# A change to a kernel

A Trainium2 kernel in Tile for eight cores. Each change is traced through the code before it is run; then its result is given, and at the end why.

## The inputs

From the reference program:

~~~python
kernel_name = 'mk_flamingo_gated_d1_seqx_r2_091c78'
~~~

The reference program's inputs, by name, type and shape, before any split over the cores:

~~~text
x: bfloat16 [16, 256, 512]
ctx_1024: bfloat16 [16, 256, 512]
g_xattn: bfloat16 [1]
g_ffn: bfloat16 [1]
L0_xattn_Wq: bfloat16 [512, 512]
L0_xattn_Wk: bfloat16 [512, 512]
L0_xattn_Wv: bfloat16 [512, 512]
L0_xattn_Wo: bfloat16 [512, 512]
L0_xattn_bo: bfloat16 [512]
L0_ffn_router_w: bfloat16 [512, 8]
L0_ffn_w_gate: bfloat16 [8, 512, 256]
L0_ffn_w_up: bfloat16 [8, 512, 256]
L0_ffn_w_down: bfloat16 [8, 256, 512]
L0_ffn_ws_gate: bfloat16 [512, 512]
L0_ffn_ws_up: bfloat16 [512, 512]
L0_ffn_ws_down: bfloat16 [512, 512]
~~~

## The kernel

This version passes the check below.

~~~python
from concourse import mybir, bass
from concourse.masks import make_identity
BF = mybir.dt.bfloat16
F32 = mybir.dt.float32
AF = mybir.ActivationFunctionType
ALU = mybir.AluOpType
AX = mybir.AxisListType
SCALE = float(1.0 / (32.0 ** 0.5))
NEG = -1.0e30
def input_shard_spec():
    cores = ("core_a", "core_b", "hbm")
    return {"x": (cores, None, None), "ctx_1024": (cores, None, None)}
def kernel(tc, ins, outs):
    nc = tc.nc
    x, ctx, out = ins["x"], ins["ctx_1024"], outs[0]
    from contextlib import ExitStack
    with ExitStack() as st:
        sb = st.enter_context(tc.sbuf_pool(name="sb", bufs=1))
        wk = st.enter_context(tc.sbuf_pool(name="wk", bufs=2))
        ps = st.enter_context(tc.psum_pool(name="ps", bufs=1))
        def bank(dtype=F32, shape=None, tag="m", bufs=2, name="m"):
            return ps.tile(shape or [128, 512], dtype, tag=tag, bufs=bufs, name=name)
        every = []
        PE = mybir.EngineType.PE
        warm = sb.tile([128, 512], BF, name="warm")
        nc.vector.memset(warm[:], 0.0)
        half = sb.tile([128, 4], F32, name="half")
        nc.vector.memset(half[:], -0.5)
        tdum = sb.tile([128, 1], F32, name="tdum")
        nc.scalar.activation(out=tdum[:], in_=half[:, 0:1], func=AF.Exp)
        ident = sb.tile([128, 128], BF, name="ident")
        make_identity(nc, ident[:])
        maskU = sb.tile([128, 2, 128], BF, name="maskU")
        nc.gpsimd.memset(maskU[:], 0.0)
        nc.gpsimd.affine_select(
            out=maskU[:], in_=maskU[:], pattern=[[0, 2], [-1, 128]], compare_op=ALU.is_ge,
            fill=NEG, base=0, channel_multiplier=1,
        )
        xs = sb.tile([128, 4, 512], BF, name="xs")
        cT = [sb.tile([128, 4, 256], BF, name=f"cT{b}") for b in range(2)]
        xv = x.rearrange("b (t p) d -> p (b t) d", p=128)
        wkq = sb.tile([128, 8, 512], BF, name="wkq", tag="big0")
        wvo = sb.tile([128, 8, 512], BF, name="wvo", tag="big1")
        wT = {"k": wkq[:, 0:4, :], "q": wkq[:, 4:8, :], "v": wvo[:, 0:4, :], "o": wvo[:, 4:8, :]}
        wraw = {"q": sb.tile([128, 4, 512], BF, name="wraw", tag="cw0")[:]}
        gx = sb.tile([128, 2], BF, name="gx")
        bo = sb.tile([128, 512], BF, name="bo")
        rw = sb.tile([128, 4, 8], BF, name="rw")
        wsg = sb.tile([128, 4, 512], BF, name="wsg")
        wsu = sb.tile([128, 4, 512], BF, name="wsu")
        wsd = sb.tile([128, 4, 512], BF, name="wsd")
        cflat = ctx.rearrange("b t d -> (b t) d")
        qv = ins["L0_xattn_Wq"].rearrange("(a p) d -> p a d", p=128)
        nc.sync.dma_start_transpose(out=cT[0][:], in_=cflat[0:256, :])
        nc.scalar.dma_start(out=xs[:, 0:2, :], in_=xv[:, 0:2, :])
        nc.sync.dma_start_transpose(out=wT["k"], in_=ins["L0_xattn_Wk"][:, :])
        nc.scalar.dma_start(out=wraw["q"][:, 0:2, :], in_=qv[:, 0:2, :])
        nc.scalar.dma_start(out=wraw["q"][:, 2:4, :], in_=qv[:, 2:4, :])
        nc.sync.dma_start_transpose(out=wT["v"], in_=ins["L0_xattn_Wv"][:, :])
        nc.scalar.dma_start(out=xs[:, 2:4, :], in_=xv[:, 2:4, :])
        nc.sync.dma_start_transpose(out=cT[1][:], in_=cflat[256:512, :])
        nc.sync.dma_start_transpose(out=wT["o"], in_=ins["L0_xattn_Wo"][:, :])
        nc.gpsimd.dma_start(out=gx[:, 0:1], in_=ins["g_xattn"].rearrange("(a o) -> a o", a=1).broadcast_to([128, 1]))
        nc.gpsimd.dma_start(out=gx[:, 1:2], in_=ins["g_ffn"].rearrange("(a o) -> a o", a=1).broadcast_to([128, 1]))
        nc.gpsimd.dma_start(out=rw[:], in_=ins["L0_ffn_router_w"].rearrange("(a p) e -> p a e", p=128))
        nc.gpsimd.dma_start(out=bo[:], in_=ins["L0_xattn_bo"].rearrange("(a o) -> a o", a=1).broadcast_to([128, 512]))
        nc.sync.dma_start(out=wsg[:], in_=ins["L0_ffn_ws_gate"].rearrange("(a p) f -> p a f", p=128))
        nc.sync.dma_start(out=wsu[:], in_=ins["L0_ffn_ws_up"].rearrange("(a p) f -> p a f", p=128))
        wg, wu, wd = [], [], []
        for e in range(8):
            g = sb.tile([128, 4, 256], BF, name=f"wg{e}")
            u = sb.tile([128, 4, 256], BF, name=f"wu{e}")
            nc.sync.dma_start(out=g[:], in_=ins["L0_ffn_w_gate"][e].rearrange("(a p) f -> p a f", p=128))
            nc.sync.dma_start(out=u[:], in_=ins["L0_ffn_w_up"][e].rearrange("(a p) f -> p a f", p=128))
            wg.append(g)
            wu.append(u)
        nc.sync.dma_start(out=wsd[:], in_=ins["L0_ffn_ws_down"].rearrange("(a p) f -> p a f", p=128))
        for e in range(8):
            d = sb.tile([128, 2, 512], BF, name=f"wd{e}")
            nc.sync.dma_start(out=d[:], in_=ins["L0_ffn_w_down"][e].rearrange("(a p) d -> p a d", p=128))
            wd.append(d)
        def evac(out_ap, in_ap, eng):
            if eng == "a":
                nc.scalar.copy(out=out_ap, in_=in_ap)
            else:
                nc.vector.tensor_copy(out=out_ap, in_=in_ap)
        def ln_stats(src, nt, name):
            mv = sb.tile([128, nt, 2], F32, name=f"mv{name}")
            for t in range(nt):
                bs = wk.tile([128, 6], F32, name="bs")
                nc.vector.bn_stats(out=bs[:], in_=src[:, t, :])
                nc.vector.bn_aggr(out=mv[:, t, :], in_=bs[:])
            rs = sb.tile([128, nt], F32, name=f"rs{name}")
            nc.vector.tensor_scalar(out=rs[:], in0=mv[:, :, 1], scalar1=1e-5, scalar2=None, op0=ALU.add)
            nc.gpsimd.tensor_tensor(out=rs[:], in0=rs[:], in1=half[:, 0:nt], op=ALU.pow)
            return mv, rs
        def ln_norm(src, nt, st_, dst):
            mv, rs = st_
            for t in range(nt):
                nc.vector.tensor_scalar(
                    out=dst[:, t, :], in0=src[:, t, :], scalar1=mv[:, t, 0:1], scalar2=rs[:, t : t + 1],
                    op0=ALU.subtract, op1=ALU.mult,
                )
        def transpose_tok(src, dst, eng, tag="m"):
            pt = bank(BF, [128, 4, 256], tag=tag)
            for kd in range(4):
                for t in range(2):
                    nc.tensor.transpose(pt[:, kd, t * 128 : (t + 1) * 128], src[:, t, kd * 128 : (kd + 1) * 128], ident[:])
            for q in range(2):
                evac(dst[q][:], pt[:, 2 * q : 2 * q + 2, :], eng[q])
        def transpose_w(n, half_, tag, eng):
            pt = bank(BF, [128, 4, 256], tag=tag)
            for kd in range(4):
                for o in range(2):
                    nc.tensor.transpose(
                        pt[:, kd, o * 128 : (o + 1) * 128], wraw[n][:, 2 * half_ + o, kd * 128 : (kd + 1) * 128], ident[:]
                    )
            dst = wT[n][:, :, half_ * 256 : (half_ + 1) * 256]
            if eng == "b":
                evac(dst[:, 0:2, :], pt[:, 0:2, :], "v")
                evac(dst[:, 2:4, :], pt[:, 2:4, :], "a")
            else:
                evac(dst, pt[:], eng)
            yield 530
        qT = [sb.tile([128, 4, 256], BF, name=f"qT{b}") for b in range(2)]
        kT = [sb.tile([128, 4, 256], BF, name=f"kT{b}") for b in range(2)]
        xT = [[sb.tile([128, 2, 256], BF, name=f"xT{b}_{q}") for q in range(2)] for b in range(2)]
        vA = [sb.tile([128, 2, 16, 33], BF, name=f"vA{b}") for b in range(2)]
        xn = sb.tile([128, 4, 512], BF, name="xn", tag="cw1")
        for b in range(2):
            nc.gpsimd.memset(vA[b][:, :, :, 32:33], 1.0)
        def proj_T(n, b, hp, eng, tag="m"):
            dst = kT[b] if n == "k" else qT[b]
            p = bank(F32, [128, 2, 256], tag=tag)
            for o2 in range(2):
                og = hp * 2 + o2
                for kd in range(4):
                    nc.tensor.matmul(
                        p[:, o2, :], lhsT=wT[n][:, kd, og * 128 : (og + 1) * 128], rhs=cT[b][:, kd, :] if n == "k" else xT[b][kd // 2][:, kd % 2, :],
                        start=(kd == 0), stop=(kd == 3),
                    )
                if o2 == 0:
                    yield 525
            dv = dst[:, hp * 2 : hp * 2 + 2, :]
            if n == "k":
                evac(dv, p[:], eng)
            elif eng == "a":
                nc.scalar.mul(out=dv, in_=p[:], mul=SCALE)
            else:
                nc.vector.tensor_scalar(out=dv, in0=p[:], scalar1=SCALE, scalar2=None, op0=ALU.mult)
            yield 525
        def proj_v(b, t, eng, tag="m", h0=0, nh=16):
            p = bank(F32, [128, nh * 32], tag=tag)
            for kd in range(4):
                nc.tensor.matmul(
                    p[:], lhsT=cT[b][:, kd, t * 128 : (t + 1) * 128], rhs=wT["v"][:, kd, h0 * 32 : (h0 + nh) * 32],
                    start=(kd == 0), stop=(kd == 3),
                )
                if kd == 1:
                    yield 33 * nh
            evac(vA[b][:, t, h0 : h0 + nh, 0:32], p[:].rearrange("p (h d) -> p h d", h=nh), eng)
            yield 33 * nh
        def run(g):
            for _ in g:
                pass
        ysb = [sb.tile([128, 2, 512], BF, name=f"ysb{b}") for b in range(2)]
        def att_S(u):
            b, og, hf = u["id"]
            rs = (2 * hf, 2 * hf + 1)
            S = ps.tile([128, 2, 512], F32, tag="s", bufs=2, name="s")
            for i, r in enumerate(rs):
                nc.tensor.matmul(
                    S[:, i, :].rearrange("p (a k) -> p a k", a=4)[:, 0:3:2, :], lhsT=ident[:], rhs=maskU[:],
                    start=True, stop=False, skip_group_check=True,
                )
            for i, r in enumerate(rs):
                sl = slice(32 * r, 32 * r + 32)
                nc.tensor.matmul(
                    S[:, i, 0:128], lhsT=qT[b][sl, og, 0:128], rhs=kT[b][sl, og, 0:128],
                    start=False, stop=True, tile_position=(32 * r, 0), skip_group_check=True,
                )
            for i, r in enumerate(rs):
                sl = slice(32 * r, 32 * r + 32)
                nc.tensor.matmul(
                    S[:, i, 128:384], lhsT=qT[b][sl, og, 128:256], rhs=kT[b][sl, og, 0:256],
                    start=False, stop=True, tile_position=(32 * r, 0), skip_group_check=True,
                )
            m0 = wk.tile([128, 2], F32, name="m0", bufs=3)
            m1 = wk.tile([128, 2], F32, name="m1", bufs=3)
            nc.vector.tensor_reduce(out=m0[:], in_=S[:, :, 0:128], axis=AX.X, op=ALU.max, negate=True)
            nc.vector.tensor_reduce(out=m1[:], in_=S[:, :, 128:384], axis=AX.X, op=ALU.max, negate=True)
            E_ = wk.tile([128, 2, 384], BF, name="E_", bufs=3)
            for i in range(2):
                nc.scalar.activation(out=E_[:, i, 0:128], in_=S[:, i, 0:128], func=AF.Exp, bias=m0[:, i : i + 1])
            for i in range(2):
                nc.scalar.activation(out=E_[:, i, 128:384], in_=S[:, i, 128:384], func=AF.Exp, bias=m1[:, i : i + 1])
            u["E"] = E_
        def att_T(u, eng):
            pp = bank(BF, [128, 2, 384], tag="a")
            for i in range(2):
                for k3 in range(3):
                    nc.tensor.transpose(pp[:, i, k3 * 128 : (k3 + 1) * 128], u["E"][:, i, k3 * 128 : (k3 + 1) * 128], ident[:])
            u["P"] = wk.tile([128, 2, 384], BF, name="P", bufs=3)
            evac(u["P"][:], pp[:], eng)
        def att_V(u):
            b, og, hf = u["id"]
            P = u["P"]
            Y = bank(F32, [128, 2, 2, 33], tag="a")
            for i in range(2):
                h = og * 4 + 2 * hf + i
                nc.tensor.matmul(Y[:, 0, i, :], lhsT=P[:, i, 0:128], rhs=vA[b][:, 0, h, :], start=True, stop=True)
                nc.tensor.matmul(Y[:, 1, i, :], lhsT=P[:, i, 128:256], rhs=vA[b][:, 0, h, :], start=True, stop=False)
                nc.tensor.matmul(Y[:, 1, i, :], lhsT=P[:, i, 256:384], rhs=vA[b][:, 1, h, :], start=False, stop=True)
            rc = wk.tile([128, 2, 2, 1], F32, name="rc", bufs=3)
            nc.vector.reciprocal(out=rc[:], in_=Y[:, :, :, 32:33])
            nc.vector.tensor_tensor(
                out=ysb[b][:, :, (og * 4 + 2 * hf) * 32 : (og * 4 + 2 * hf + 2) * 32].rearrange("p a (h d) -> p a h d", h=2),
                in0=Y[:, :, :, 0:32], in1=rc[:].broadcast_to([128, 2, 2, 32]), op=ALU.mult,
            )
        tg = sb.tile([128, 2], F32, name="tg")
        xb = sb.tile([128, 4, 512], F32, name="xb", tag="big2")
        tgbo = sb.tile([128, 512], F32, name="tgbo")
        yT = [[sb.tile([128, 2, 256], BF, name=f"yT{b}_{q}") for q in range(2)] for b in range(2)]
        x2 = [sb.tile([128, 2, 512], F32, name=f"x2_{b}") for b in range(2)]
        x2n = [sb.tile([128, 2, 512], BF, name=f"x2n{b}") for b in range(2)]
        x2T = [[sb.tile([128, 2, 256], BF, name=f"x2T{b}_{q}") for q in range(2)] for b in range(2)]
        wbc = [None, None]
        def post_steps(b):
            keep = {}
            def s0():
                transpose_tok(ysb[b], yT[b], "va", tag="ma"[b])
            def s1(t):
                p = bank(tag="ma"[b])
                for kd in range(4):
                    nc.tensor.matmul(
                        p[:], lhsT=yT[b][kd // 2][:, kd % 2, t * 128 : (t + 1) * 128], rhs=wT["o"][:, kd, :],
                        start=(kd == 0), stop=(kd == 3),
                    )
                nc.vector.scalar_tensor_tensor(
                    out=x2[b][:, t, :], in0=p[:], scalar=tg[:, 0:1], in1=xb[:, 2 * b + t, :], op0=ALU.mult, op1=ALU.add
                )
                if t == 1:
                    keep["ln"] = ln_stats(x2[b], 2, f"f{b}")
            def s1b():
                ln_norm(x2[b], 2, keep["ln"], x2n[b])
            def s2():
                transpose_tok(x2n[b], x2T[b], "va", tag="ma"[b])
            wts = sb.tile([128, 2, 8], BF, name=f"wts{b}")
            def s3():
                lp = bank(F32, [128, 2, 8], tag="a")
                for t in range(2):
                    for kd in range(4):
                        nc.tensor.matmul(
                            lp[:, t, :], lhsT=x2T[b][kd // 2][:, kd % 2, t * 128 : (t + 1) * 128], rhs=rw[:, kd, :],
                            start=(kd == 0), stop=(kd == 3),
                        )
                lg = sb.tile([128, 2, 8], F32, name=f"lg{b}")
                nc.vector.tensor_copy(out=lg[:], in_=lp[:])
                srt = sb.tile([128, 2, 8], F32, name=f"srt{b}")
                ew = sb.tile([128, 2, 8], F32, name=f"ew{b}")
                sm = sb.tile([128, 2], F32, name=f"sm{b}")
                for t in range(2):
                    nc.vector.max(out=srt[:, t, :], in_=lg[:, t, :])
                nm = sb.tile([128, 2], F32, name=f"nm{b}")
                nc.vector.tensor_scalar(out=nm[:], in0=srt[:, :, 0], scalar1=-1.0, scalar2=None, op0=ALU.mult)
                for t in range(2):
                    nc.scalar.activation(
                        out=ew[:, t, :], in_=lg[:, t, :], func=AF.Exp, bias=nm[:, t : t + 1], accum_out=sm[:, t : t + 1]
                    )
                keep.update(lg=lg, srt=srt, ew=ew, sm=sm)
            def s3b():
                lg, srt, ew, sm = keep["lg"], keep["srt"], keep["ew"], keep["sm"]
                rsm = sb.tile([128, 2], F32, name=f"rsm{b}")
                nc.vector.reciprocal(out=rsm[:], in_=sm[:])
                for t in range(2):
                    nc.vector.scalar_tensor_tensor(
                        out=ew[:, t, :], in0=lg[:, t, :], scalar=srt[:, t, 5:6], in1=ew[:, t, :], op0=ALU.is_ge, op1=ALU.mult
                    )
                    nc.vector.tensor_scalar(
                        out=wts[:, t, :], in0=ew[:, t, :], scalar1=rsm[:, t : t + 1], scalar2=None, op0=ALU.mult
                    )
                wbc[b] = sb.tile([128, 8, 256], BF, name=f"wbc{b}", tag=f"cw{b}")
            def s4(ep):
                p = bank(F32, [128, 2, 256], tag="a")
                for e2 in range(2):
                    for t in range(2):
                        nc.tensor.matmul(
                            p[:, e2, t * 128 : (t + 1) * 128],
                            lhsT=wts[:, t, ep * 2 + e2 : ep * 2 + e2 + 1].broadcast_to([128, 128]), rhs=ident[:],
                            start=True, stop=True,
                        )
                evac(wbc[b][:, ep * 2 : ep * 2 + 2, :], p[:], "va"[ep % 2])
            return s0, s1, s1b, s2, s3, s3b, s4
        hs = [sb.tile([128, 20, 256], BF, name=f"hs{b}", tag=f"big{3 + b}") for b in range(2)]
        def glu(b, k, tanh, own, pool_scale):
            wg_, wu_, f0, dst, e = (wsg, wsu, 256 * k, 2 * k, None) if k < 2 else (wg[k - 2], wu[k - 2], 0, 2 * k, k - 2)
            if own:
                g = bank(F32, [128, 2, 256])[:]
                u = bank(F32, [128, 2, 256])[:]
            else:
                gu = ps.tile([128, 2, 2, 256], F32, tag="s", bufs=2, name="s")
                g, u = gu[:, 0], gu[:, 1]
            def mm(w_, o, ft):
                fs = slice(f0 + ft * 128, f0 + (ft + 1) * 128)
                for kd in range(4):
                    nc.tensor.matmul(o[:, ft, :], lhsT=w_[:, kd, fs], rhs=x2T[b][kd // 2][:, kd % 2, :], start=(kd == 0), stop=(kd == 3))
            s = wk.tile([128, 2, 256], BF, name="s_act", bufs=3)
            def act():
                if tanh:
                    th = wk.tile([128, 2, 256], F32, name="th", bufs=2)
                    nc.scalar.activation(out=th[:], in_=g, func=AF.Tanh, scale=0.5)
                    return th
                nc.scalar.activation(out=s[:], in_=g, func=AF.Silu)
            mm(wg_, g, 0)
            yield 525
            mm(wg_, g, 1)
            if own:
                th = act()
            yield 525
            mm(wu_, u, 0)
            yield 525
            mm(wu_, u, 1)
            if not own:
                th = act()
            if tanh:
                nc.vector.scalar_tensor_tensor(out=s[:], in0=th[:], scalar=1.0, in1=g, op0=ALU.add, op1=ALU.mult)
            sc = 0.5
            h = hs[b][:, dst : dst + 2, :] if e is None else wk.tile([128, 2, 256], BF, name="h", bufs=3)[:]
            if tanh:
                nc.vector.scalar_tensor_tensor(out=h, in0=u, scalar=sc, in1=s[:], op0=ALU.mult, op1=ALU.mult)
            else:
                nc.vector.tensor_tensor(out=h, in0=u, in1=s[:], op=ALU.mult)
            if e is not None:
                for ft in range(2):
                    (nc.gpsimd if pool_scale else nc.vector).tensor_tensor(
                        out=hs[b][:, dst + ft, :], in0=h[:, ft, :], in1=wbc[b][:, e, :], op=ALU.mult
                    )
            yield 525
        oc = [sb.tile([128, 512], BF, name=f"oc{i}") for i in range(4)]
        def down(b, t, cols=(0, 512)):
            c0, c1 = cols
            p = bank(F32, [128, c1 - c0])
            ts_ = slice(t * 128, (t + 1) * 128)
            for j in range(20):
                rhs = wsd[:, j, c0:c1] if j < 4 else wd[(j - 4) // 2][:, (j - 4) % 2, c0:c1]
                nc.tensor.matmul(p[:], lhsT=hs[b][:, j, ts_], rhs=rhs, start=(j == 0), stop=(j == 19))
                if j % 2 == 1 and j < 19:
                    yield 525
            nc.vector.scalar_tensor_tensor(
                out=oc[2 * b + t][:, c0:c1], in0=p[:], scalar=tg[:, 1:2], in1=x2[b][:, t, c0:c1], op0=ALU.mult, op1=ALU.add
            )
            yield 525
        def chain(*gs):
            for g in gs:
                yield from g
        def call(f, *a):
            f(*a)
            yield 500
        def pump(g, ns):
            while ns > 0:
                got = next(g, None)
                if got is None:
                    return
                ns -= got
        ET = mybir.EngineType
        mctx = tc.manual_schedule(engines={ET.PE, ET.DVE, ET.Activation, ET.Pool})
        mctx.__enter__()
        wps = bank(tag="a")
        def heat(n):
            for _ in range(n):
                nc.tensor.matmul(wps[:], lhsT=warm[:, 0:128], rhs=warm[:], start=True, stop=True)
        heat(9)
        ln0 = ln_stats(xs[:, 0:2, :], 2, "1a")
        run(transpose_w("q", 0, "m", "a"))
        heat(3)
        ln_norm(xs[:, 0:2, :], 2, ln0, xn[:, 0:2, :])
        run(transpose_w("q", 1, "m", "a"))
        run(proj_T("k", 0, 0, "a"))
        transpose_tok(xn[:, 0:2, :], xT[0], "va", tag="a")
        run(proj_T("k", 0, 1, "a"))
        run(proj_T("q", 0, 0, "v"))
        units = [{"id": (b, og, hf)} for b in range(2) for og in range(4) for hf in range(2)]
        att_S(units[0])
        run(proj_v(0, 0, "a"))
        att_S(units[1])
        run(proj_v(0, 1, "a"))
        fill = chain(
            proj_T("q", 0, 1, "a"), proj_T("k", 1, 0, "a"),
            call(transpose_tok, xn[:, 2:4, :], xT[1], "va"), proj_T("q", 1, 0, "a"),
            proj_v(1, 0, "a"), proj_v(1, 1, "a"),
        )
        fill2 = chain(proj_T("k", 1, 1, "a"), proj_T("q", 1, 1, "a"))
        p0 = post_steps(0)
        p1 = post_steps(1)
        moe0 = chain(*[glu(0, k, k < 7, k < 4, True) for k in range(10)])
        for i in range(17):
            if i < 16:
                att_T(units[i], "v" if i < 8 else "a")
            if i == 1:
                ln_norm(xs[:, 2:4, :], 2, ln1, xn[:, 2:4, :])
            if i + 2 < 16:
                if i + 2 == 8:
                    run(fill)
                if i + 2 == 12:
                    run(fill2)
                att_S(units[i + 2])
            if i < 7:
                pump(fill, 500)
            elif i == 9:
                p0[0]()
                pump(fill2, 1050)
            elif i == 10:
                p0[1](0)
                p0[1](1)
            elif i == 12:
                p0[3]()
            elif i >= 13:
                pump(moe0, 1000)
            if i == 7 or i == 8:
                pump(fill2, 1050)
            if i > 0:
                att_V(units[i - 1])
            if i == 0:
                ln1 = ln_stats(xs[:, 2:4, :], 2, "1b")
                nc.scalar.activation(out=tg[:], in_=gx[:], func=AF.Tanh)
                nc.gpsimd.tensor_scalar(out=tgbo[:], in0=bo[:], scalar1=tg[:, 0:1], scalar2=None, op0=ALU.mult)
                for t in range(4):
                    nc.gpsimd.tensor_tensor(out=xb[:, t, :], in0=xs[:, t, :], in1=tgbo[:], op=ALU.add)
            if i < 7:
                pump(fill, 500)
            elif i == 11:
                p0[2]()
            elif i == 13:
                p0[4]()
            elif i == 14:
                p0[5]()
                pump(moe0, 500)
            elif i >= 15:
                pump(moe0, 1000)
                p0[6](2 * (i - 15))
                p0[6](2 * (i - 15) + 1)
        pump(moe0, 1050)
        p1[0]()
        pump(moe0, 1050)
        p1[1](0)
        p1[1](1)
        pump(moe0, 3150)
        p1[2]()
        pump(moe0, 1050)
        p1[3]()
        pump(moe0, 1050)
        p1[4]()
        pump(moe0, 1050)
        p1[5]()
        pump(moe0, 1050)
        for ep in range(4):
            p1[6](ep)
            pump(moe0, 500)
        run(moe0)
        moe1 = chain(*[glu(1, k, False, False, False) for k in range(10)])
        pump(moe1, 4200)
        run(down(0, 0))
        run(down(0, 1))
        run(moe1)
        run(down(1, 0))
        run(down(1, 1))
        mctx.__exit__(None, None, None)
        ov = out.rearrange("(r b) (t p) d -> b t p r d", b=2, t=2)
        for c in range(4):
            every.append(sb.tile([128, 8, 512], BF, name=f"ev{c}", tag=f"big{c}"))
        for c in range(4):
            with tc.collective(replica_groups=[list(range(8))], shared_outs=[every[c][:]], sems=1) as cc:
                inc = cc.remote_dma_broadcast_einops(
                    every[c][:], oc[c][:], remote_sem=cc.sems[0], repeat="R p f -> S p R f"
                )
                cc.wait_inc(cc.sems[0], inc, acquire=[every[c][:]])
            nc.sync.dma_start(out=ov[c // 2, c % 2], in_=every[c][:])
~~~

## The check

Each version is built for the chip and then run in the instruction-level simulator with its race detector on. The run must end, and the outputs must be finite and agree with the reference within bounds. A version can fail by a data race, a semaphore race, a deadlock, NaN or inf, wrong values, a read of memory that it has not written, or a refusal by the build. The simulator fills memory that was never written with NaN and refuses most reads of bytes that still belong to an earlier tile. Tile gives a tile its slot at its first write; tiles of one tag take their slots in the order in which the code first writes them, while other ready work may be reordered; a deadlock over slots is found when the kernel is built. The race detector takes semaphore waits and drains, with what follows from them, as order. Queue order serves between TensorE's matmuls and transposes, except in the row-tile case below; on another engine it does not order a compute instruction's write after an earlier compute instruction's read, whatever the distance. It also counts as data races, when nothing orders them, two engines on one PSUM bank and 32-partition quadrant, reads included; two matmuls from different row tiles of one tiling mode into one bank and quadrant; and two Pool instructions in which different Q7 cores both read or both write the same 16 partitions, the cores being counted from each operand's start partition. A wait on an engine's compute instruction covers its earlier compute instructions. Most reads of SBUF or PSUM bytes last written under another tensor's name are refused, padding included.

## Change 1, to the kernel above

~~~diff
--- before.py
+++ after.py
@@ -1,4 +1,5 @@
 from concourse import mybir, bass
+from concourse.libnrt import PhysicalAddress, get_dma_mask_from_physical, logical_to_physical_core_id
 from concourse.masks import make_identity
 BF = mybir.dt.bfloat16
 F32 = mybir.dt.float32
@@ -337,6 +338,7 @@
                     )
             yield 525
         oc = [sb.tile([128, 512], BF, name=f"oc{i}") for i in range(4)]
+        every.extend(sb.tile([128, 7, 512], BF, name=f"ev{c}", tag=f"big{c}") for c in range(3))
         def down(b, t, cols=(0, 512)):
             c0, c1 = cols
             p = bank(F32, [128, c1 - c0])
@@ -459,19 +461,43 @@
         run(moe0)
         moe1 = chain(*[glu(1, k, False, False, False) for k in range(10)])
         pump(moe1, 4200)
-        run(down(0, 0))
-        run(down(0, 1))
-        run(moe1)
-        run(down(1, 0))
-        run(down(1, 1))
+        ov = out.rearrange("(r b) (t p) d -> b t p r d", b=2, t=2)
+        every.append(sb.tile([128, 7, 512], BF, name="ev3", tag="ev3"))
+        with tc.collective(replica_groups=[list(range(8))], shared_outs=[e[:] for e in every], sems=4) as cc:
+            def phys(arm, rank):
+                first = arm.logical - arm.logical % 8
+                return logical_to_physical_core_id(first + rank, arm.node_id_4, trn_type="TRN2")
+            def ship(k, pieces):
+                for c, c0, c1 in pieces:
+                    nc.sync.dma_start(out=ov[c // 2, c % 2][:, 0, c0:c1], in_=oc[c][:, c0:c1])
+                dsts = [every[c][:] for c, _, _ in pieces]
+                for arm in tc.SwitchCoreId([ET.Pool, ET.SP], n=256):
+                    rank = arm.logical % 8
+                    root = phys(arm, 0)
+                    if rank == 0:
+                        cc.wait_entry_barrier(synchronizes=dsts)
+                        total = sum(
+                            bin(get_dma_mask_from_physical(phys(arm, r), root)).count("1") for r in range(1, 8)
+                        )
+                        cc.wait_inc(cc.sems[k], total * len(pieces), acquire=dsts)
+                        for c, c0, c1 in pieces:
+                            nc.sync.dma_start(out=ov[c // 2, c % 2][:, 1:8, c0:c1], in_=every[c][:, :, c0:c1])
+                    else:
+                        pa = PhysicalAddress.from_phys(root, node_id=arm.node_id_4)
+                        for c, c0, c1 in pieces:
+                            cc.remote_dma(
+                                every[c][:, rank - 1, c0:c1], oc[c][:, c0:c1], remote_sem=cc.sems[k],
+                                pid=pa.pnc, routing_id=pa.rid,
+                                dma_engine_mask=get_dma_mask_from_physical(int(arm.pa.phys), root),
+                            )
+            run(down(0, 0))
+            run(down(0, 1))
+            ship(0, [(0, 0, 512), (1, 0, 512)])
+            run(moe1)
+            run(down(1, 0))
+            ship(1, [(2, 0, 512)])
+            run(down(1, 1, (0, 256)))
+            ship(2, [(3, 0, 256)])
+            run(down(1, 1, (256, 512)))
+            ship(3, [(3, 256, 512)])
         mctx.__exit__(None, None, None)
-        ov = out.rearrange("(r b) (t p) d -> b t p r d", b=2, t=2)
-        for c in range(4):
-            every.append(sb.tile([128, 8, 512], BF, name=f"ev{c}", tag=f"big{c}"))
-        for c in range(4):
-            with tc.collective(replica_groups=[list(range(8))], shared_outs=[every[c][:]], sems=1) as cc:
-                inc = cc.remote_dma_broadcast_einops(
-                    every[c][:], oc[c][:], remote_sem=cc.sems[0], repeat="R p f -> S p R f"
-                )
-                cc.wait_inc(cc.sems[0], inc, acquire=[every[c][:]])
-            nc.sync.dma_start(out=ov[c // 2, c % 2], in_=every[c][:])
~~~

### Trace

1. The hunks in order.
   - Import: `PhysicalAddress`, `get_dma_mask_from_physical` and `logical_to_physical_core_id` are added.
   - After `oc`: three tiles `[128, 7, 512]` BF take tags `big0`, `big1`, `big2`. They were 8 slices wide, and there was a fourth on `big3`.
   - Tail: `ov` moves up and `ev3` gets its own tag. One collective with `sems=4` replaces four collectives with `sems=1`.
   - `ship` writes slice 0 of `ov` locally, then branches by core. Rank 0 waits and stores slices 1..7; every other rank sends its `oc` to rank 0.
   - `down(1, 1)` is split into columns 0:256 and 256:512. The block after `mctx.__exit__` goes.

2. Space. `ev3` adds 7*512*2 = 7168 bytes per partition. `big0` holds `wkq` at 8192, `big1` holds `wvo` at 8192 and `big2` holds `xb` at 4*512*4 = 8192, so tiles of 7168 do not enlarge them. Large `sb` tiles:
   - `warm`, `ident`, `maskU`, `xs`, `cT`: about 10004.
   - `big0` and `big1` 16384, `cw0` and `cw1` 8192, `bo` and `rw` about 1092.
   - Shared expert 12288, routed experts 49152.
   - `qT`, `kT`, `xT` 12288, `vA` 4224, `ysb` 4096, `big2` 8192, `tgbo` 2048.
   - `yT` 4096, `x2` 8192, `x2n` and `x2T` 8192, `hs` 20480, `oc` 4096.

   That is about 173016, and 180184 with `ev3`. The `wk` pool adds 4608 + 4608 + 3072 + 4096 + 3072 = 19456 plus small tiles. The total is near 199.6 thousand plus small padded tiles, against about 208 KiB = 212992 usable by the Trainium skill's SBUF page. Over 10 KiB remain, so space closes.

3. Slots. Could a peer write into `big0` while this core still reads `wkq`? `wkq` is last read in `proj_T` of `fill2`, `wvo` in `p1[1]` through `wT["o"]`, and `xb` in the `scalar_tensor_tensor` of `p1[1](1)`. All are emitted before the `with tc.collective(...)` line. `shared_outs=[e[:] for e in every]` claims the tiles there, as the four old collectives did, so the slot predecessors are all earlier in code. `hs[0]` on `big3` is no longer replaced. There is no slot cycle: nothing emitted after the collective starts is needed to release `wkq`, `wvo` or `xb`.

4. The sender's side of readiness. A send must not land before rank 0 has released its slots. Rank 0 calls `cc.wait_entry_barrier(synchronizes=dsts)`; the senders call only `cc.remote_dma`. The old code also sent without an explicit barrier call, through `remote_dma_broadcast_einops`. Whether the plain `remote_dma` includes that wait is in lines left out. Rank 0 sends nothing, so an explicit wait on its arm fits a design in which a send carries its own wait. No printed line shows a missing wait, but this point stays open.

5. Slices and indices. Rank r in 1..7 writes `every[c][:, rank - 1, c0:c1]`: rank 1 gives slice 0, rank 4 slice 3, rank 7 slice 6. The store is `ov[...][:, 1:8, c0:c1]` from `every[c][:, :, c0:c1]`, so slice 0 goes to r = 1 and slice 6 to r = 7. `ov[c // 2, c % 2]` has order p, r, d: the store is [128, 7, c1 - c0] on both sides, and the local store [128, c1 - c0]. For c = 3 both indices are 1, which matches `oc[2 * b + t]`. Partitions stay in dim 0 on the SBUF side.

6. Semaphore counts. Rank 0 waits for `total * len(pieces)` on `cc.sems[k]`. `total` sums the set bits of the mask from each r to root, and each sender passes the mask formed from its own `arm.pa.phys` and `root`. With n set bits per sender and one increment per engine:
   - `ship(0)` expects 7n*2, from two sends by each of seven ranks.
   - `ship(1)`, `ship(2)` and `ship(3)` expect 7n each.

   The Trainium skill's DMA page says each participating engine posts +1, which supports counting engines, and it warns that an intermediate value does not say which bytes landed. Here the wait is for the full sum, and each ship has its own semaphore, so later sends cannot fill an earlier count. If `remote_dma` incremented by a fixed 16 the count could differ; that line is left out. The semaphore question closes on `cc.sems[k]` with k = 0, 1, 2, 3.

7. Split tile `every[3]`. `ship(2)` acquires all of `every[3][:]`, though only columns 0:256 have been announced. Is anything read early? The store reads `every[c][:, :, c0:c1]`, columns 0:256 only. `ship(3)` writes 256:512 and waits on `cc.sems[3]` before reading them. Bytes are disjoint, so no read meets unwritten data.

8. `oc[3]` while in flight. The `ship(2)` send reads columns 0:256 while `down(1, 1, (256, 512))` writes 256:512 of the same tile. These are disjoint too. Each `down` accumulates 20 matmuls, `start=(j == 0)` through `stop=(j == 19)`, into its own `[128, c1 - c0]` bank tile, evacuated by DVE. Tag `m` has two slots and the next group waits for its slot. Over j = 0, 9, 19 the right-hand slices are `wsd[:, 0]`, `wd[2][:, 1]`, `wd[7][:, 1]`, each cut to `c0:c1`.

9. `down(0, 0)` through `ship(0)` now run before `run(moe1)`. `moe1` uses `pool_scale` False, so its scaling is on DVE and Pool is left to the collective. A blocked Pool or SP arm on rank 0 holds no producer of `oc`. Peers' sends need their own DVE writes and rank 0's readiness, which is given at collective entry. Expert weights were issued on SP far earlier. No cycle appears.

10. Which cores hold the answer? The old code stored the gathered tensor on every core. Now ranks 1..7 write only r = 0 of their `out`, with their own data. If every core's `out` were compared, the rest would stay unwritten. `ins` has an `input_shard_spec`, but nothing printed says how outputs are collected, and an asymmetric gather only makes sense where core 0's copy is the one read. The deciding line is not printed.

11. Addresses. `first = arm.logical - arm.logical % 8` plus rank gives the group's cores. `root` is mapped through the same function on waiter and sender, so both agree on the `root` of the masks. `PhysicalAddress.from_phys` supplies `pnc` and `rid`. All names used are imported or defined before use; `every` is extended before `ship` runs.

12. Weighing. Space, slots, indices, semaphore separation and the split tile close on printed lines. Left open are the output rule for ranks 1..7, which would show as NaN or wrong values, and the implicit entry wait in `remote_dma`. The riskiest new access is the remote write into `every[c]` on rank 0, held by `shared_outs` with the entry barrier and closed on the reading side by `cc.wait_inc(cc.sems[k], total * len(pieces), acquire=dsts)`. The forecast is a pass, with moderate confidence.

Verdict before the run: it passes the check (chance of passing: 64 in 100).

### Result

The version passed the check.

## Why change 1 passed

A near version read memory that it had not written, or went out of bounds:

~~~text
concourse.bass_interp.WorkerFailure: Worker process crashed during simulation: 6 (exit code 1)
Worker 6 raised RuntimeError: Attempt to read data for sbuf tensor ev0_231 (id: 81) accessed memory that's potentially conflicting with
- wkq_122 (line 43, id: 14)
~~~

From that version to this one:

~~~diff
--- before.py
+++ after.py
@@ -472,5 +472,5 @@
                     nc.sync.dma_start(out=ov[c // 2, c % 2][:, 0, c0:c1], in_=oc[c][:, c0:c1])
                 dsts = [every[c][:] for c, _, _ in pieces]
-                for arm in tc.SwitchCoreId([ET.Pool], n=256):
+                for arm in tc.SwitchCoreId([ET.Pool, ET.SP], n=256):
                     rank = arm.logical % 8
                     root = phys(arm, 0)
@@ -481,4 +481,6 @@
                         )
                         cc.wait_inc(cc.sems[k], total * len(pieces), acquire=dsts)
+                        for c, c0, c1 in pieces:
+                            nc.sync.dma_start(out=ov[c // 2, c % 2][:, 1:8, c0:c1], in_=every[c][:, :, c0:c1])
                     else:
                         pa = PhysicalAddress.from_phys(root, node_id=arm.node_id_4)
@@ -489,6 +491,4 @@
                                 dma_engine_mask=get_dma_mask_from_physical(int(arm.pa.phys), root),
                             )
-                for c, c0, c1 in pieces:
-                    nc.sync.dma_start(out=ov[c // 2, c % 2][:, 1:8, c0:c1], in_=every[c][:, :, c0:c1])
             run(down(0, 0))
             run(down(0, 1))
~~~

The change could most easily have broken at the store of `every[c]`. Only rank 0 receives anything; on ranks 1 to 7 the tile named `ev0`, in tag `big0`, is never written and its bytes still belong to `wkq`. The line that keeps this right is the store `nc.sync.dma_start(out=ov[c // 2, c % 2][:, 1:8, c0:c1], in_=every[c][:, :, c0:c1])` standing inside `if rank == 0:`, with `ET.SP` among the engines of `tc.SwitchCoreId` so that the arm can carry an SP DMA.

In the near version the same store stood after the switch, on every core. Worker 6 read `ev0` there and was refused because the bytes still belonged to `wkq`: a core whose own arm had announced no increment and which received no data. The join of the switch pads such an arm up to rank 0's total, so the wait after the join did not stop the read. The check's rule on bytes last written under another tensor's name decides it.

On rank 0 the store follows `cc.wait_inc(cc.sems[k], total * len(pieces), acquire=dsts)`. That call only declares the count and holds no engine; the store waits because it reads an acquired buffer, and it waits for its own arm's total. Each `ship` has its own semaphore, so no later send can fill an earlier count.

On a chip. No chip run of this version is shown, and a pass in the simulator leaves that open.

The trace in hindsight. The forecast was right. Step 5 pairs the rank 0 store with the slices and step 6 with its count, but no step says that ranks 1 to 7 must not read `every`, which is what the near version got wrong.

Step 6 says "Here the wait is for the full sum": the sum is right, but the call executes nothing by default; the store waits through `acquire=`. Step 9's "A blocked Pool or SP arm on rank 0" is false for Pool on that call: no Pool wait runs there.

The pass settles, for the simulator, step 4's left-out entry wait, step 6's increment per engine and step 10's guess about which outputs are compared. The totals of step 2 are estimates, and the build accepted the space.

To carry over. When an all-core gather becomes a gather to one core, check that every read of the receive tile sits in the arm of the core that receives, since elsewhere the slot still holds an earlier tile's bytes, or bytes that were never written.
